# A change to a kernel

A Trainium2 kernel in raw Bass. Each change is traced through the code before it is run; then its result is given, and at the end why.

## The inputs

From the reference program:

~~~python
kernel_name = 'mk_prb_d1_jaxref_r8_e1c067'
~~~

The reference program's inputs, by name, type and shape:

~~~text
L0_attn_x: float32 [16, 256, 128]
L0_attn_Wq: float32 [128, 128]
L0_attn_bq: float32 [128]
L0_attn_Wk: float32 [128, 128]
L0_attn_bk: float32 [128]
L0_attn_Wv: float32 [128, 128]
L0_attn_bv: float32 [128]
L0_attn_gamma: float32 [128]
L0_attn_beta: float32 [128]
L0_ffn_rms_weight: float32 [128]
L0_ffn_gate_w: float32 [8, 128]
L0_ffn_w1: float32 [8, 448, 128]
L0_ffn_w2: float32 [8, 128, 448]
L0_ffn_w3: float32 [8, 448, 128]
~~~

## The kernel

This version passes the check below. Parts that the changes do not touch are left out, as marked.

~~~python
from contextlib import ExitStack
import concourse.bass as bass
from concourse import mybir
ALU = mybir.AluOpType
ACT = mybir.ActivationFunctionType
AXX = mybir.AxisListType.X
F32 = mybir.dt.float32
BF16 = mybir.dt.bfloat16
I32 = mybir.dt.int32
U32 = mybir.dt.uint32
P = 128
B, T, C = 16, 256, 128
NT = B * T // P
H, DH = 16, 8
NEG = -(2.0 ** 32)
SCALE = 1.0 / float(DH) ** 0.5
CH = 4
CT = NT // CH
HALF = NT // 2
PAIRS = [(0, 0), (1, 1), (2, 0), (0, 1), (1, 0), (0, 2)]
Q_RUNS = [(0, 0, 3), (3, 0, 2), (5, 0, 1)]
K_RUNS = 2
KROW = len(PAIRS) * DH
MROW = KROW + 1
ROWS = MROW + 2
HIGH12 = 0xFFFFF000
E_, I_ = 8, 448
IQ = I_ // 4
# ... lines 29 to 31 left out
SQRT_SEED = 532369198.0
class When:
    def __init__(self, turn, r, span):
        self.turn, self.r, self.span = turn, r, span
        self.par = r % 2
        whole = isinstance(turn, int) and turn == 0
        self.first = whole and r < 2
        self.first4 = whole and r < 4
        self.zero = whole and r == 0
    def number(self):
        return self.turn * self.span + self.r
    def all(self, per, k):
        return self.turn * (self.span * per) + (self.r * per + k)
    def before(self, per, k=None, n=1):
        return self.turn * (self.span * per) + ((self.r - n) * per + (per if k is None else k))
    def two_before(self, per, k):
        return self.before(per, k, 2)
    def own(self, per, back=0):
        return self.turn * (self.span // 2 * per) + ((self.r - back) // 2 + 1) * per
    def own4(self, per):
        return self.turn * per + per
def build(nc, x, wq, bq, wk, bk, wv, bv, gamma, beta, rms_w, gate_wt, w13, w2t, out, dbg):
    with ExitStack() as ctx:
        def sb(name, shape, dt=F32):
            return ctx.enter_context(nc.sbuf_tensor(name, shape, dt))
        def sem(name):
            return ctx.enter_context(nc.semaphore(name))
# ... lines 59 to 63 left out
        y_tok = nc.dram_tensor("y_tok", (2 * B * T + NM * ST, C), F32).ap()
        X = sb("X", [P, NT, C])
        XN = sb("XN", [P, NT, C])
        Z = sb("Z", [P, NT, C])
        XNT = sb("XNT", [C, NT * P])
        tmp = sb("tmp", [P, 2, 5, CT * C])
        quo, qhi, qlo, phh, plh = ([tmp[:, i, k, :].rearrange("p (t c) -> p t c", c=C) for i in range(2)]
                                   for k in range(5))
        flat = tmp[:].rearrange("p a k n -> p (a k n)")
        half = [flat[:, h * HALF * C:(h + 1) * HALF * C] for h in range(2)]
# ... lines 74 to 80 stand in the diff
        wq_s, wk_s, wv_s = sb("wq_s", [C, C]), sb("wk_s", [C, C]), sb("wv_s", [C, C])
        bq_s, bk_s, rmsw_s = sb("bq_s", [C, 1]), sb("bk_s", [C, 1]), sb("rmsw_s", [C, 1])
        gate_s, gatew = sb("gate_s", [C, 8]), sb("gatew", [C, 8])
        bv_s = sb("bv_s", [1, C])
        gam_b, bet_b = sb("gam_b", [P, C]), sb("bet_b", [P, C])
        ident, identb = sb("ident", [P, P]), sb("identb", [P, P], BF16)
        ones1 = sb("ones1", [1, P])
        zero, tick = sb("zero", [P, 1]), sb("tick", [P, 1])
        onesb = sb("onesb", [1, 2, T], BF16)
        mq = sb("mq", [P, 4, P], BF16)
        mk = sb("mk", [P, 4, P], BF16)
        mrow = sb("mrow", [NT, P], BF16)
# ... lines 93 to 95 left out
        part = [sb(f"part{i}", [P, 2, 3, T], BF16) for i in range(2)]
        QA2 = [sb(f"QA{i}", [P, H, T], BF16) for i in range(2)]
        KA2 = [sb(f"KA{i}", [P, H, T], BF16) for i in range(2)]
        QA, KA = ([pair[i // 2][64 * (i % 2):64 * (i % 2) + ROWS] for i in range(4)] for pair in (QA2, KA2))
        VA = [sb(f"VA{i}", [P, 2, H, 32]) for i in range(2)]
# ... lines 101 to 108 left out
        logit = sb("logit", [P, NT, 8])
# ... lines 110 to 119 left out
        tiles, ends, base = sb("tiles", [P, E_]), sb("ends", [P, E_]), sb("base", [P, E_])
# ... lines 121 to 133 left out
        lnr, lns = VA[0][:, 1].rearrange("p (s h) d -> p s (h d)", s=2)[:, :, 0:C], [sb(f"lns{i}", [P, 2]) for i in range(5)]
        E0 = ctx.enter_context(nc.psum_tensor("E0", [P, 4, T], F32))
        E1 = ctx.enter_context(nc.psum_tensor("E1", [P, 4, P], F32))
        MX = [ctx.enter_context(nc.psum_tensor(f"MX{i}", [P, 512], F32)) for i in range(2)]
        PV = ctx.enter_context(nc.psum_tensor("PV", [P, 2, T], F32))
        TR = ctx.enter_context(nc.psum_tensor("TR", [P, H, 32], F32))
        MI = ctx.enter_context(nc.psum_tensor("MI", [P, 512], F32))
        x_in = [sem(f"x_in{c}") for c in range(2)]
        w_in, c_in = sem("w_in"), sem("c_in")
# ... lines 143 to 148 stand in the diff
        t_neg, v_mrow, mask_out = sem("t_neg"), sem("v_mrow"), sem("mask_out")
        xnt_in = [sem(f"xnt_in{i}") for i in range(2)]
        part_out = [sem(f"part_out{i}") for i in range(2)]
        aug_in = [sem(f"aug_in{i}") for i in range(2)]
        m_in = [sem(f"m_in{i}") for i in range(2)]
        t_PJ, t_VB, t_MT = sem("t_PJ"), sem("t_VB"), sem("t_MT")
        t_E0, t_E1, t_MX, t_PV, t_TR = sem("t_E0"), sem("t_E1"), sem("t_MX"), sem("t_PV"), sem("t_TR")
        a_mt, a_qk, a_p0, a_p1, a_ot = sem("a_mt"), sem("a_qk"), sem("a_p0"), sem("a_p1"), sem("a_ot")
        v_V, v_max, v_O, v_oc = (sem("v_V"), sem("v_max"), sem("v_O"), sem("v_oc"))
        parts_made, m_made = sem("parts_made"), sem("m_made")
        g_rest, v_rest, g_xx = sem("g_rest"), sem("v_rest"), sem("g_xx")
        out_done = sem("out_done")
        zeroed, z_out = sem("zeroed"), sem("z_out")
        v_rrms, g_hn = sem("v_rrms"), sem("g_hn")
        v_rk, v_ln, y_in = sem("v_rk"), sem("v_ln"), [sem(f"y_in{c}") for c in range(4)]
        v_sel, t_rank, v_dlt, a_ex = sem("v_sel"), sem("t_rank"), sem("v_dlt"), sem("a_ex")
        v_slot = sem("v_slot")
        scat = sem("scat")
        slots_in = [sem(f"slots_in{i}") for i in range(4)]
        w_slot = [sem(f"w_slot{i}") for i in range(2)]
        w2_slot = [sem(f"w2_slot{i}") for i in range(2)]
        t_hT, v_hT, t_A, t_G, a_sg, v_uT = sem("t_hT"), sem("v_hT"), sem("t_A"), sem("t_G"), sem("a_sg"), sem("v_uT")
        t_o, a_o, t_eo, v_eo = sem("t_o"), sem("a_o"), sem("t_eo"), sem("v_eo")
        eo_out = [sem(f"eo_out{i}") for i in range(2)]
        g_tick, g_pad = sem("g_tick"), sem("g_pad")
# ... lines 174 to 176 left out
        N_AUG = 16 * (len(Q_RUNS) + K_RUNS + 1)
        def steps(eng, do):
            for t in range(-4, 3):
                do(lambda off: When((t + off) // 4, (t + off) % 4, 4), lambda off: 0 <= t + off < B, t)
            with eng.Fori(0, 2) as j:
                for s in range(3, 7):
                    do(lambda off: When(j + (s + off) // 4, (s + off) % 4, 4), lambda off: True, None)
            for t in range(11, 17):
                do(lambda off: When((t + off) // 4, (t + off) % 4, 4), lambda off: 0 <= t + off < B, t)
        FIRST_OF_DVE = 3
        def tile_steps(eng, do):
            for j in range(-2, 2):
                do(lambda off: When((j + off) // 4, (j + off) % 4, 4), lambda off: 0 <= j + off < NM, None)
# ... lines 190 to 196 stand in the diff
        def _(sp):
            for h in range(2):
                sl = slice(h * HALF, (h + 1) * HALF)
                sp.dma_start(X[:, sl, :], x_v[:, sl, :]).then_inc(x_in[h], 16)
            for dst, src in ((wq_s, wq), (wk_s, wk), (wv_s, wv), (gate_s, gate_wt)):
                sp.dma_start(dst[:], src).then_inc(w_in, 16)
            for dst, src in ((bq_s, bq), (bk_s, bk), (rmsw_s, rms_w)):
                sp.dma_start(dst[:], src.rearrange("(p o) -> p o", o=1)).then_inc(w_in, 16)
            sp.dma_start(bv_s[:], bv.rearrange("(o c) -> o c", o=1)).then_inc(w_in, 16)
            sp.dma_start(gam_b[:], gamma.partition_broadcast(P)).then_inc(w_in, 16)
            sp.dma_start(bet_b[:], beta.partition_broadcast(P)).then_inc(w_in, 16)
            sp.wait_ge(consts, N_CONST)
            for i in range(4):
# ... lines 210 to 212 left out
                for r in range(2):
                    sp.dma_start(KA[i][MROW + r:MROW + r + 1, :, :], minus).then_inc(c_in, 16)
            scr_m = scr_mask.rearrange("t p -> (t p)").rearrange("(o n) -> o n", o=1)
            def do(at, has, t):
# ... lines 217 to 219 left out
                if t == -3:
                    sp.wait_ge(v_mrow, 1)
                    sp.dma_start(scr_mask, mrow[:]).then_inc(mask_out, 16)
                    sp.wait_ge(mask_out, 16)
                if has(2):
# ... lines 225 to 227 left out
                    sp.dma_start(xnt[w.par][:], XNT[:, bass.ds(w.number() * T, T)]).then_inc(xnt_in[w.par], 16)
                if has(3):
                    w = at(3)
                    if not w.first4:
                        sp.wait_ge(t_E1, w.before(4, 4, n=4))
                    mine = scr_m[:, bass.ds(w.number() * T, T)]
                    sp.dma_start(KA[w.r][KROW:KROW + 1, :, :],
                                 mine.unsqueeze(1).broadcast_to([1, H, T])).then_inc(aug_in[w.par], 16)
                    sp.wait_ge(part_out[w.par], w.own(16))
                    part_rows = [scr[w.r, side].rearrange("c (d h) t -> (c d) h t", d=DH) for side in range(2)]
                    for n, c, k in Q_RUNS:
                        sp.dma_start(QA[w.r][n * DH:(n + k) * DH],
                                     part_rows[0][c * DH:(c + k) * DH]).then_inc(aug_in[w.par], 16)
                    kq = scr[w.r, 1].rearrange("c (d h) t -> c d (h t)", d=DH)
                    sp.dma_start(KA[w.r][0:4 * DH],
                                 part_rows[1][0:2 * DH].unsqueeze(0).broadcast_to([2, 2 * DH, H, T])
                                 .rearrange("r c h t -> r c (h t)")).then_inc(aug_in[w.par], 16)
                    sp.dma_start(KA[w.r][4 * DH:6 * DH], kq[0:3:2]).then_inc(aug_in[w.par], 16)
                if has(1):
                    w = at(1)
                    sp.wait_ge(m_made, w.all(1, 1))
                    for r in range(2):
                        sp.dma_start(QA[w.r][MROW + r:MROW + r + 1, :, :],
                                     mpart[:, r, :]).then_inc(m_in[w.par], 16)
                if has(4):
                    w = at(4)
                    sp.wait_ge(parts_made, w.all(1, 1))
                    sp.dma_start(scr[w.r].rearrange("s c u t -> u (s c) t"),
                                 part[w.par][:].rearrange("u s c t -> u (s c) t")).then_inc(part_out[w.par], 16)
# ... lines 257 to 259 left out
            def tile(at, has, settled):
                if has(2):
                    w = at(2)
                    expert = sp.value_load(tex[0:1, bass.ds(w.number(), 1)], min_val=0, max_val=E_ - 1)
                    if not w.first4:
                        sp.wait_ge(eo_out[w.par], w.own(32, back=4))
# ... lines 266 to 290 left out
        def _(pool):
# ... lines 292 to 313 left out
            nc.gpsimd.memset(VA[0][:, :, :, DH:DH + 1], 1.0).then_inc(consts, 1)
            nc.gpsimd.memset(VA[1][:, :, :, DH:DH + 1], 1.0).then_inc(consts, 1)
            nc.gpsimd.affine_select(out=ident[:], in_=ident[:], compare_op=ALU.is_equal, fill=0.0, base=0,
                                    pattern=[[-1, P]], channel_multiplier=1).then_inc(consts, 1)
            nc.gpsimd.affine_select(out=mq[:], in_=mq[:], compare_op=ALU.is_ge, fill=NEG, base=0,
                                    pattern=[[0, 4], [-1, P]], channel_multiplier=1).then_inc(consts, 1)
            nc.gpsimd.affine_select(out=mk[:], in_=mk[:], compare_op=ALU.is_ge, fill=NEG, base=0,
                                    pattern=[[0, 4], [1, P]], channel_multiplier=-1).then_inc(consts, 1)
            nc.gpsimd.affine_select(out=tri[:], in_=tri[:], compare_op=ALU.is_gt, fill=0.0, base=0,
# ... lines 323 to 331 stand in the diff
                    nc.gpsimd.tensor_tensor(o[c % 2], qlo[c % 2], st[n][:, sl].unsqueeze(2).broadcast_to([P, CT, C]),
                                            ALU.mult).then_inc(g_prod, 1)
            def do(at, has, t):
                if t is None or t >= FIRST_OF_DVE:
                    return
                if has(1):
                    w = at(1)
                    pool.wait_ge(a_mt, w.all(2, 2))
                    nc.gpsimd.tensor_tensor(mpart[:, 1, :], mfull[:], mpart[:, 0, :], ALU.subtract).then_inc(m_made, 1)
                w = at(4)
                pool.wait_ge(a_qk, w.all(4, 4))
                if not w.zero:
                    pool.wait_ge(parts_made, w.before(1))
                f, pt = qkf[w.par], part[w.par]
                nc.gpsimd.tensor_tensor(rest[:], f[:], pt[:, :, 0, :], ALU.subtract).then_inc(g_rest, 1)
                pool.wait_ge(g_rest, w.all(2, 1))
                nc.gpsimd.tensor_tensor(pt[:, :, 1, :], rest[:], zero[:].unsqueeze(2).broadcast_to([P, 2, T]),
                                        ALU.add).then_inc(g_rest, 1)
# ... lines 350 to 359 left out
            nc.gpsimd.tensor_tensor(HN[:, :, 0:C], XN[:], st["rrms"][:].unsqueeze(2).broadcast_to([P, NT, C]),
                                    ALU.mult).then_inc(g_hn, 1)
            pool.wait_ge(v_slot, 1)
            for i, wt in enumerate((wt1, wt2)):
# ... lines 364 to 367 left out
                nc.gpsimd.tensor_tensor(HN[:, :, C + 1:C + 2], wt[:].unsqueeze(2),
                                        zero[:].unsqueeze(2).broadcast_to([P, NT, 1]), ALU.add).then_inc(g_hn, 1)
                pool.wait_ge(g_hn, 3 + 2 * i)
                for t in range(NT):
                    nc.gpsimd.indirect_dma_start(
                        out=slots, out_offset=bass.IndirectOffsetOnAxis(ap=slot[i][:, t:t + 1], axis=0),
                        in_=HN[:, t, :], in_offset=None).then_inc(scat, 16)
            nc.gpsimd.tensor_tensor(X[:], X[:], XN[:], ALU.add).then_inc(g_xx, 1)
            def tile(at, has, settled):
                if has(-1):
                    w = at(-1)
                    pool.wait_ge(v_eo, w.all(1, 1))
                    nc.gpsimd.tensor_tensor(tick[:], zero[:], zero[:], ALU.add).then_inc(g_tick, 1)
                    for s in range(2):
                        nc.gpsimd.indirect_dma_start(
                            out=y_tok, out_offset=bass.IndirectOffsetOnAxis(
# ... lines 384 to 389 stand in the diff
                for q in range(2 * c, 2 * c + 2):
# ... lines 391 to 416 stand in the diff
                    if not (w.zero and g < 2):
                        act.wait_ge(t_PV, w.all(4, g - 1))
                    nc.scalar.activation(p0[g % 2][:], E0[:], ACT.Exp, scale=SCALE).then_inc(a_p0, 1)
                    act.wait_ge(t_E1, n)
                    nc.scalar.activation(p1[g % 2][:], E1[:], ACT.Exp, scale=SCALE).then_inc(a_p1, 1)
                def out_t(w, g):
# ... lines 423 to 425 left out
                    nc.scalar.copy(ot[w.par][:, g, :], PV[:, 0, :]).then_inc(a_ot, 1)
                if has(0):
                    exps(at(0), 0)
                if has(1):
                    w = at(1)
                    act.wait_ge(t_MT, w.all(1, 1))
                    if not w.zero:
                        act.wait_ge(m_made, w.before(1))
# ... lines 434 to 461 left out
            def tile(at, has, settled):
# ... lines 463 to 469 left out
                if has(0):
# ... lines 471 to 474 left out
                    nc.scalar.copy(oT[w.par], PV[:, 0, :]).then_inc(a_o, 1)
            tile_steps(act, tile)
        @block.vector
        def _(dve):
            seq = [0]
            def link(ins):
                seq[0] += 1
# ... lines 482 to 497 stand in the diff
                    link(nc.vector.reciprocal(u, y))
                    link(STT(v, a, 0.5, u, ALU.mult, ALU.mult))
                    link(STT(y, y, 0.5, v, ALU.mult, ALU.add))
            def root_exact(a, y):
                yh, yl, r, u, v = (st[n][:] for n in ("yh", "yl", "r", "u", "v"))
                link(TS(yh.bitcast(U32), y.bitcast(U32), HIGH12, None, ALU.bitwise_and))
                link(TT(yl, y, yh, ALU.subtract))
                link(TT(r, yh, yh, ALU.mult))
                link(TT(r, a, r, ALU.subtract))
                link(TT(v, yh, yl, ALU.mult))
                link(STT(r, v, -2.0, r, ALU.mult, ALU.add))
                link(TT(v, yl, yl, ALU.mult))
                link(TT(r, r, v, ALU.subtract))
                link(nc.vector.reciprocal(u, y))
                link(STT(r, r, 0.5, u, ALU.mult, ALU.mult))
                link(TT(y, y, r, ALU.add))
# ... lines 514 to 546 stand in the diff
                for i, p in enumerate((phh, qhi, plh, qlo)):
                    if i < 2:
                        dve.wait_ge(a_prod, (2 * c + 1 + i) * CT)
                    else:
                        dve.wait_ge(g_prod, 2 * c + i - 1)
# ... lines 552 to 568 stand in the diff
                                          half[h].rearrange("p (t c) -> p t c", c=C), AXX))
# ... lines 570 to 579 stand in the diff
                    dve.wait_ge(t_MT, w.two_before(1, 1))
                bank = MX[u % 2][:]
                if u < 4:
                    o, i = mx[w.par][:, 0, 4 * u:4 * u + 4], bank.rearrange("p (h k) -> p h k", h=4)
                else:
                    o, i = mx[w.par][:, 1, 2 * u - 8:2 * u - 6], bank.rearrange("p (h k) -> p h k", h=2)
                nc.vector.reduce_max(o, i, AXX).then_inc(v_max, 1)
            def attended(w, blk):
                dve.wait_ge(t_TR, w.all(2, blk + 1))
                tile = w.number() * 2 + blk
                k = blk * 4
                if blk == 0 and not w.zero:
                    dve.wait_ge(v_oc, w.before(8))
                TS(den[:], TR[:, :, DH], 1e-30, None, ALU.max).then_inc(v_oc, 1)
                dve.wait_ge(v_oc, w.all(8, k + 1))
                nc.vector.reciprocal(rden[:], den[:]).then_inc(v_oc, 1)
                dve.wait_ge(v_oc, w.all(8, k + 2))
                TS(den[:], rden[:], st["mask"][:, bass.ds(tile, 1)], None, ALU.mult).then_inc(v_oc, 1)
                dve.wait_ge(v_oc, w.all(8, k + 3))
                z = Z[:, bass.ds(tile, 1), :].rearrange("p o c -> p (o c)")
                TT(z.rearrange("p (h d) -> p h d", h=H), TR[:, :, 0:DH],
                   den[:].unsqueeze(2).broadcast_to([P, H, DH]), ALU.mult).then_inc(v_O, 1)
                dve.wait_ge(v_O, w.all(2, blk + 1))
# ... lines 603 to 608 stand in the diff
                for i in range(2):
                    link(nc.vector.reduce_max(top[i][:], lg, AXX))
                    link(TT(ohs[:], lg, wide_e(top[i][:]), ALU.is_equal))
                    link(TT(ohs[:], ohs[:], rank8[:].unsqueeze(1).broadcast_to([P, NT, E_]), ALU.mult))
                    link(nc.vector.reduce_max(first[:], ohs[:], AXX))
                    link(TT(oh[i][:], ohs[:], wide_e(first[:]), ALU.is_equal))
                    if i == 0:
                        link(STT(lg2[:], oh[0][:], -1e30, lg, ALU.mult, ALU.add))
                        lg = lg2[:]
                TT(sel[:], oh[0][:], oh[1][:], ALU.add).then_inc(v_sel, 1)
                TT(dlt[:], top[1][:], top[0][:], ALU.subtract).then_inc(v_dlt, 1)
            def rank():
                dve.wait_ge(v_rk, 1)
# ... lines 622 to 647 left out
            def do(at, has, t):
# ... lines 649 to 657 left out
                for u in range(12):
# ... lines 659 to 662 left out
                    if u == 5 and t == 1:
                        dve.wait_ge(v_logit, 1)
                        dve.wait_ge(t_rank, 1)
                        nc.vector.tensor_copy(rk[:].rearrange("p k t e -> p (k t e)"), MI[:]).then_inc(v_rk, 1)
                    if u == 5 and has(1) and (t is None or t >= FIRST_OF_DVE):
                        w = at(1)
                        dve.wait_ge(a_mt, w.all(2, 2))
                        dve.wait_ge(m_made, w.before(1))
                        TT(mpart[:, 1, :], mfull[:], mpart[:, 0, :], ALU.subtract).then_inc(m_made, 1)
                if has(4) and (t is None or t >= FIRST_OF_DVE):
                    w = at(4)
                    dve.wait_ge(a_qk, w.all(4, 4))
                    dve.wait_ge(parts_made, w.before(1))
                    f, pt = qkf[w.par], part[w.par]
                    n = 2 * (FIRST_OF_DVE + 4)
                    TT(rest[:], f[:], pt[:, :, 0, :], ALU.subtract).then_inc(v_rest, 1)
                    dve.wait_ge(v_rest, w.all(2, 1 - n))
                    TT(pt[:, :, 1, :], rest[:], zero[:].unsqueeze(2).broadcast_to([P, 2, T]),
# ... lines 681 to 686 stand in the diff
                    rank()
                if t == 2:
# ... lines 689 to 696 stand in the diff
                    dve.wait_ge(v_ln, w.all(N_LN, k[0]))
                tiles = bass.ds(w.number() * 2, 2)
                z = Z[:, tiles, :]
# ... lines 700 to 718 stand in the diff
                dve.wait_ge(a_sg, w.all(2, h + 1))
                dve.wait_ge(t_G, w.all(2, h + 1))
                if not w.first:
                    dve.wait_ge(t_o, w.two_before(1, 1))
                TT(uT[w.par][:, 2 * h:2 * h + 2, :], sg[h], MOE_G[h][0:IQ], ALU.mult).then_inc(v_uT, 1)
            def tile(at, has, settled):
                if has(1):
                    gated(at(1), 0)
                if has(-1):
                    w = at(-1)
                    dve.wait_ge(t_eo, w.all(1, 1))
                    if not w.first:
                        dve.wait_ge(eo_out[w.par], w.own(32, back=2))
                    if not w.zero:
# ... lines 733 to 738 stand in the diff
                    w = at(2)
                    dve.wait_ge(t_hT, w.all(1, 1))
# ... lines 741 to 748 stand in the diff
                dve.wait_ge(y_in[c], 32)
                link(TT(X[:, s, :], X[:, s, :], y1[:, s, :], ALU.add))
                TT(X[:, s, :], X[:, s, :], y2[:, s, :], ALU.add).then_inc(out_done, 1)
        @block.tensor
        def _(pe):
            mm = nc.tensor.matmul
# ... lines 755 to 762 stand in the diff
                        pe.wait_ge(a_turn, q - 1)
                    bank = E0[:, 2 * (q % 2):2 * (q % 2) + 2, :].rearrange("p a (b t) -> p (a b) t", t=P)
# ... lines 765 to 779 stand in the diff
                    pe.wait_ge(v_max, w.all(12, u - 1))
                blk = u // 4 > 0
                n = 2 if blk else 4
                width = 256 if blk else 128
                q0 = 128 if blk else 0
                for i in range(n):
                    h = (2 * (u - 4) if blk else 4 * u) + i
                    mm(bank[:, i * width:(i + 1) * width], q[0:KROW + 1, h, q0:q0 + P], k[0:KROW + 1, h, 0:width],
                       start=(i == 0), stop=False, skip_group_check=True)
                diag = bank[:].rearrange("p (h k) -> p h k", h=n)[:, :, width - P:width]
                mm(diag, identb[:], mq[:, 0:n, :], start=False, stop=True, skip_group_check=True).then_inc(t_MX, 1)
            def exp_scores(w, g):
                q, k = QA[w.r], KA[w.r]
                if g == 0:
                    pe.wait_ge(m_in[w.par], w.own(32))
                if not (w.zero and g == 0):
                    pe.wait_ge(a_p0, w.all(4, g))
                for half in range(2):
# ... lines 798 to 800 left out
                    last = mm(E0[:, 2 * half:2 * half + 2, 0:P], identb[:], mk[:, 0:2, :],
# ... lines 802 to 811 left out
            def weigh(w, g):
# ... lines 813 to 822 left out
                for i in range(4):
                    last = mm(o[32 * i:32 * i + 32, P:T], va[:, 1, 4 * g + i, :], p1[g % 2][:, i, :],
                              start=False, stop=True, skip_group_check=True)
                last.then_inc(t_PV, 1)
            def turn(w, blk):
# ... lines 828 to 831 left out
                for g in range(4):
                    last = nc.tensor.transpose(TR[:, 4 * g:4 * g + 4, :], ot[w.par][:, g, blk * P:(blk + 1) * P], ident[:])
                last.then_inc(t_TR, 1)
            def do(at, has, t):
                def maxima(*units):
                    if has(2):
                        w = at(2)
                        if 0 in units:
# ... lines 840 to 845 stand in the diff
                    w = at(1)
                    if has(3):
                        pe.wait_ge(a_qk, w.all(4, 12))
                    elif has(2):
                        pe.wait_ge(a_qk, w.all(4, 8))
                    else:
                        pe.wait_ge(a_qk, w.all(4, 4))
                    pe.wait_ge(xnt_in[w.par], w.own(16))
                    for s in range(2):
                        mm(MI[:, s * C:(s + 1) * C], xnt[w.par][:, s * P:(s + 1) * P], wv_s[:],
                           start=(s == 0), stop=False, skip_group_check=True)
                        last = mm(MI[:, s * C:(s + 1) * C], ones1[:], bv_s[:], start=False, stop=True,
                                  skip_group_check=True)
                    last.then_inc(t_VB, 1)
                maxima(0, 1)
                if has(1):
# ... lines 862 to 864 left out
                    for blk in range(2):
                        last = nc.tensor.transpose(MI[0:H, blk * P:(blk + 1) * P], mx[w.par][:, blk, :], ident[:])
# ... lines 867 to 874 left out
                if t == 1:
                    pe.wait_ge(v_sel, 1)
                    pe.wait_ge(a_mt, at(1).all(2, 2))
                    s2 = sel[:].rearrange("p t e -> p (t e)")
                    mm(MI[:, 0:T], tri[:], s2, start=True, stop=False, skip_group_check=True)
                    mm(MI[:, T:2 * T], onesm[:], s2, start=False, stop=True, skip_group_check=True).then_inc(t_rank, 1)
                maxima(5)
                if has(0):
                    exp_scores(at(0), 2)
                    weigh(at(0), 1)
# ... lines 885 to 902 stand in the diff
                    weigh(at(0), 2)
                maxima(9, 10)
                if has(0):
# ... lines 906 to 913 left out
            pe.wait_ge(a_mt, 2 * B)
            def hidden(w, h):
# ... lines 916 to 918 left out
                for q in range(2):
                    last = mm(MOE_E0[h][0:IQ, q, :], wt[:, 0, 2 * h + q, :], hT[w.par],
# ... lines 921 to 924 left out
                for q in range(2):
                    last = mm(MOE_G[h][0:IQ, q, :], wt[:, 1, 2 * h + q, :], hT[w.par],
                              start=(q == 0), stop=True, skip_group_check=True)
                last.then_inc(t_G, 1)
            def tile(at, has, settled):
# ... lines 930 to 934 left out
                if has(-1):
# ... lines 936 to 939 left out
                    for s in range(2):
                        last = nc.tensor.transpose(TR[:, 4 * s:4 * s + 4, :], oT[w.par][:, s * P:(s + 1) * P], ident[:])
# ... lines 942 to 944 left out
                if has(2):
# ... lines 946 to 949 left out
                    for s in range(2):
                        last = nc.tensor.transpose(MI[:, s * P:(s + 1) * P], hs[w.r][:, s, 0:C], ident[:])
                    last.then_inc(t_hT, 1)
                if has(0):
# ... lines 954 to 958 left out
                    for q in range(4):
                        last = mm(PV[:, 0, :], w2s[w.par][:, q, :], uT[w.par][:, q, :],
# ... lines 961 to 969 left out
    E, I, D = n["w1"].shape
# ... lines 971 to 989 left out
~~~

## The check

Each version is built for the chip and then run in the instruction-level simulator with its race detector on. The run must end, and the outputs must be finite and agree with the reference within bounds. A version can fail by a data race, a semaphore race, a deadlock, NaN or inf, wrong values, a read of memory that it has not written, or a refusal by the build. The simulator fills memory that was never written with NaN and refuses most reads of bytes that still belong to an earlier tile.

## Change 1, to the kernel above

~~~diff
--- before.py
+++ after.py
@@ -74,7 +74,7 @@
         HN = flat[:, 0:NT * ROW].rearrange("p (t c) -> p t c", c=ROW)
         pad = flat[:, 0:NM * ST // P * ROW].rearrange("p (n c) -> p n c", c=ROW)
         y1, y2 = (flat[:, k * NT * C:(k + 1) * NT * C].rearrange("p (t c) -> p t c", c=C) for k in range(2))
-        lanes = sb("lanes", [P, HALF, 16])
+        lanes = flat[:, 2 * HALF * C:2 * HALF * C + NT * 16].rearrange("p (t l) -> p t l", l=16)
         anew = Z[:].rearrange("p t c -> p (t c)")[:, 0:HALF * C]
         st = {n: sb("st_" + n, [P, NT]) for n in
               ("mean", "a", "y", "u", "v", "yh", "yl", "r", "sdh", "sdl", "rs", "mask", "neg", "rrms")}
@@ -143,6 +143,7 @@
         consts = sem("consts")
         v_chain = sem("v_chain")
         v_xn, v_gw, v_neg = sem("v_xn"), sem("v_gw"), sem("v_neg")
+        v_cen, g_sq, v_rs, a_quo, g_lo = sem("v_cen"), sem("g_sq"), sem("v_rs"), sem("a_quo"), sem("g_lo")
         v_split, a_prod, g_prod = sem("v_split"), sem("a_prod"), sem("g_prod")
         t_turn, a_turn, t_logit, v_logit, a_sq = (sem("t_turn"), sem("a_turn"), sem("t_logit"), sem("v_logit"),
                                                   sem("a_sq"))
@@ -190,7 +191,7 @@
             with eng.Fori(0, B // 2) as i:
                 for s in range(2, 6):
                     do(lambda off: When(i + (s + off) // 4, (s + off) % 4, 4), lambda off: True,
-                       When(i, (s - 2) // 2, 2) if s % 2 == 0 else None)
+                       (When(i, (s - 2) // 2, 2), s % 2))
             for j in range(2 * B + 2, NM + 1):
                 do(lambda off: When((j + off) // 4, (j + off) % 4, 4), lambda off: 0 <= j + off < NM, None)
         @block.sync
@@ -323,9 +324,14 @@
                                     pattern=[[1, P]], channel_multiplier=-1).then_inc(consts, 1)
             pool.wait_ge(consts, N_CONST + 6)
             nc.gpsimd.tensor_copy(identb[:], ident[:]).then_inc(consts, 1)
+            pool.wait_ge(v_cen, 1)
+            nc.gpsimd.tensor_tensor(half[0].rearrange("p (t c) -> p t c", c=C), XN[:, 0:HALF, :], XN[:, 0:HALF, :],
+                                    ALU.mult).then_inc(g_sq, 1)
             for c in range(CH):
                 sl = slice(c * CT, (c + 1) * CT)
                 pool.wait_ge(v_split, c + 1)
+                nc.gpsimd.tensor_tensor(qlo[c % 2], quo[c % 2], qhi[c % 2], ALU.subtract).then_inc(g_lo, 1)
+                pool.wait_ge(g_lo, c + 1)
                 for k, (o, n) in enumerate(((plh, "sdh"), (qlo, "sdl"))):
                     if k:
                         pool.wait_ge(g_prod, 2 * c + 1)
@@ -384,6 +390,7 @@
                                 ap=hs[w.r][:, s, C:C + 1].bitcast(I32), axis=0),
                             in_=eo[w.par][:, s, :], in_offset=None).then_inc(eo_out[w.par], 16)
             tile_steps(pool, tile)
+        TRM = TR[0:NT, 0:4, :].rearrange("p a b -> p (a b)")
         @block.scalar
         def _(act):
             def turned(c):
@@ -391,26 +398,47 @@
                     act.wait_ge(t_turn, q + 1)
                     nc.scalar.copy(XNT[:, q * 4 * P:(q + 1) * 4 * P],
                                    E0[:, 2 * (q % 2):2 * (q % 2) + 2, :]).then_inc(a_turn, 1)
-            for c in range(CH):
-                act.wait_ge(v_split, c + 1)
+            def quotient(c):
+                if c == 0:
+                    act.wait_ge(v_rs, 1)
+                if c >= 2:
+                    act.wait_ge(v_xn, c - 1)
+                for t in range(CT):
+                    n = c * CT + t
+                    nc.scalar.activation(quo[c % 2][:, t, :], XN[:, n, :], ACT.Copy,
+                                         scale=st["rs"][:, n:n + 1]).then_inc(a_quo, 1)
+            def products(c):
                 for k, (o, n) in enumerate(((phh, "sdh"), (qhi, "sdl"))):
                     if k:
                         act.wait_ge(a_prod, (2 * c + 1) * CT)
+                        act.wait_ge(g_lo, c + 1)
+                    else:
+                        act.wait_ge(v_split, c + 1)
                     for t in range(CT):
                         nc.scalar.activation(o[c % 2][:, t, :], qhi[c % 2][:, t, :], ACT.Copy,
                                              scale=st[n][:, c * CT + t:c * CT + t + 1]).then_inc(a_prod, 1)
-                if c:
-                    turned(c - 1)
-            turned(CH - 1)
-            act.wait_ge(t_neg, 1)
-            nc.scalar.copy(mrow[:], MI[0:NT, 0:P]).then_inc(v_mrow, 1)
-            for h in range(2):
-                if h == 0:
-                    act.wait_ge(v_xn, CH)
-                nc.scalar.activation(half[h], XN[:, h * HALF:(h + 1) * HALF, :].rearrange("p t c -> p (t c)"),
-                                     ACT.Square).then_inc(a_sq, 1)
-            act.wait_ge(w_in, 160)
             def do(at, has, t):
+                if t == -4:
+                    quotient(0)
+                    quotient(1)
+                    products(0)
+                    quotient(2)
+                    products(1)
+                    turned(0)
+                    quotient(3)
+                    products(2)
+                    turned(1)
+                    act.wait_ge(w_in, 160)
+                if t == -3:
+                    products(3)
+                    turned(2)
+                if t == -2:
+                    turned(3)
+                    for h in range(2):
+                        nc.scalar.activation(half[h], XN[:, h * HALF:(h + 1) * HALF, :].rearrange("p t c -> p (t c)"),
+                                             ACT.Square).then_inc(a_sq, 1)
+                    act.wait_ge(t_neg, 1)
+                    nc.scalar.copy(mrow[:], TRM).then_inc(v_mrow, 1)
                 def exps(w, g):
                     n = w.all(4, g + 1)
                     act.wait_ge(t_E0, n)
@@ -482,16 +510,17 @@
                 ins.then_inc(v_chain, 1)
                 dve.wait_ge(v_chain, seq[0])
             TT, TS, STT = nc.vector.tensor_tensor, nc.vector.tensor_scalar, nc.vector.scalar_tensor_tensor
-            def row_sum(src):
-                link(TT(lanes[:], src[:, :, 0:16], src[:, :, 16:32], ALU.add))
+            def row_sum(src, n):
+                ln = lanes[:, 0:n, :]
+                link(TT(ln, src[:, :, 0:16], src[:, :, 16:32], ALU.add))
                 for k in range(2, 8):
-                    link(TT(lanes[:], lanes[:], src[:, :, 16 * k:16 * k + 16], ALU.add))
-                l4 = lanes[:].rearrange("p t (a b l) -> p t a b l", a=2, b=2)
+                    link(TT(ln, ln, src[:, :, 16 * k:16 * k + 16], ALU.add))
+                l4 = ln.rearrange("p t (a b l) -> p t a b l", a=2, b=2)
                 for a in range(2):
                     link(TT(l4[:, :, a, 0, :], l4[:, :, a, 0, :], l4[:, :, a, 1, :], ALU.add))
                 link(TT(l4[:, :, 0, 0, :], l4[:, :, 0, 0, :], l4[:, :, 1, 0, :], ALU.add))
-                link(TT(lanes[:, :, 0:4:2], lanes[:, :, 0:4:2], lanes[:, :, 1:4:2], ALU.add))
-                link(TT(lanes[:, :, 0:1], lanes[:, :, 0:1], lanes[:, :, 2:3], ALU.add))
+                link(TT(ln[:, :, 0:4:2], ln[:, :, 0:4:2], ln[:, :, 1:4:2], ALU.add))
+                link(TT(ln[:, :, 0:1], ln[:, :, 0:1], ln[:, :, 2:3], ALU.add))
             def root(a, y, u, v, link):
                 link(TS(y.bitcast(I32), a.bitcast(I32), 0.5, SQRT_SEED, ALU.mult, ALU.add))
                 for _ in range(3):
@@ -514,33 +543,36 @@
             sv = {n: v[:] for n, v in st.items()}
             def wide(n, s):
                 return st[n][:, s].unsqueeze(2).broadcast_to([P, s.stop - s.start, C])
-            dve.wait_ge(w_in, 160)
-            TS(gatew[:], gate_s[:], rmsw_s[:, 0:1], None, ALU.mult).then_inc(v_gw, 1)
+            for h in range(2):
+                s = slice(h * HALF, (h + 1) * HALF)
+                cen = XN[:, s, :]
+                dve.wait_ge(x_in[h], 16)
+                row_sum(X[:, s, :], HALF)
+                link(TS(st["mean"][:, s], lanes[:, 0:HALF, 0], 1.0 / C, None, ALU.mult))
+                TT(cen, X[:, s, :], wide("mean", s), ALU.subtract).then_inc(v_cen, 1)
+            dve.wait_ge(v_cen, 2)
+            link(TT(half[1].rearrange("p (t c) -> p t c", c=C), cen, cen, ALU.mult))
             dve.wait_ge(zeroed, 2)
             for h in range(2):
-                s = slice(h * HALF, (h + 1) * HALF)
-                cen, sq = XN[:, s, :], half[h]
-                dve.wait_ge(x_in[h], 16)
-                row_sum(X[:, s, :])
-                link(TS(st["mean"][:, s], lanes[:, :, 0], 1.0 / C, None, ALU.mult))
-                link(TT(cen, X[:, s, :], wide("mean", s), ALU.subtract))
-                link(TT(half[h].rearrange("p (t c) -> p t c", c=C), cen, cen, ALU.mult))
-                link(nc.vector.tensor_tensor_scan(sq, anew, sq, 0.0, ALU.mult, ALU.add))
-                sw = half[h].rearrange("p (t w i) -> p t w i", w=4, i=32)[:, :, :, 31]
-                link(TT(st["a"][:, s], sw[:, :, 0], sw[:, :, 1], ALU.add))
-                for i in range(2, 4):
-                    link(TT(st["a"][:, s], st["a"][:, s], sw[:, :, i], ALU.add))
+                if h == 0:
+                    dve.wait_ge(g_sq, 1)
+                link(nc.vector.tensor_tensor_scan(half[h], anew, half[h], 0.0, ALU.mult, ALU.add))
+            sw = flat[:, 0:NT * C].rearrange("p (t w i) -> p t w i", w=4, i=32)[:, :, :, 31]
+            link(TT(sv["a"], sw[:, :, 0], sw[:, :, 1], ALU.add))
+            for i in range(2, 4):
+                link(TT(sv["a"], sv["a"], sw[:, :, i], ALU.add))
             link(TS(sv["a"], sv["a"], 1.0 / C, 1e-5, ALU.mult, ALU.add))
             root(sv["a"], sv["y"], sv["u"], sv["v"], link)
             root_exact(sv["a"], sv["y"])
-            link(nc.vector.reciprocal(sv["rs"], sv["y"]))
+            nc.vector.reciprocal(sv["rs"], sv["y"]).then_inc(v_rs, 1)
             link(TS(sv["sdh"].bitcast(U32), sv["y"].bitcast(U32), HIGH12, None, ALU.bitwise_and))
             link(TT(sv["sdl"], sv["y"], sv["sdh"], ALU.subtract))
             def split(c):
-                s, k = slice(c * CT, (c + 1) * CT), c % 2
-                link(TT(quo[k], XN[:, s, :], wide("rs", s), ALU.mult))
-                link(TS(qhi[k].bitcast(U32), quo[k].bitcast(U32), HIGH12, None, ALU.bitwise_and))
-                TT(qlo[k], quo[k], qhi[k], ALU.subtract).then_inc(v_split, 1)
+                k = c % 2
+                dve.wait_ge(a_quo, (c + 1) * CT)
+                if c >= 2:
+                    dve.wait_ge(v_xn, c - 1)
+                TS(qhi[k].bitcast(U32), quo[k].bitcast(U32), HIGH12, None, ALU.bitwise_and).then_inc(v_split, 1)
             def remainder(c):
                 s, k = slice(c * CT, (c + 1) * CT), c % 2
                 cen = XN[:, s, :]
@@ -552,17 +584,18 @@
                     link(TT(cen, cen, p[k], ALU.subtract))
                 link(TT(cen, cen, wide("rs", s), ALU.mult))
                 TT(cen, quo[k], cen, ALU.add).then_inc(v_xn, 1)
-                dve.wait_ge(v_xn, c + 1)
             split(0)
+            split(1)
             for c in range(CH):
-                if c + 1 < CH:
-                    split(c + 1)
                 remainder(c)
-            for h in range(2):
-                s = slice(h * HALF, (h + 1) * HALF)
-                row_sum(XN[:, s, :])
-                link(TS(st["mask"][:, s], lanes[:, :, 0], 0.0, None, ALU.not_equal))
+                if c + 2 < CH:
+                    split(c + 2)
+            dve.wait_ge(v_xn, CH)
+            row_sum(XN[:], NT)
+            link(TS(sv["mask"], lanes[:, :, 0], 0.0, None, ALU.not_equal))
             TS(sv["neg"], sv["mask"], 1.0, -NEG, ALU.subtract, ALU.mult).then_inc(v_neg, 1)
+            dve.wait_ge(w_in, 160)
+            TS(gatew[:], gate_s[:], rmsw_s[:, 0:1], None, ALU.mult).then_inc(v_gw, 1)
             for h in range(2):
                 dve.wait_ge(a_sq, h + 1)
                 link(nc.vector.reduce_sum(st["rrms"][:, h * HALF:(h + 1) * HALF],
@@ -570,10 +603,6 @@
             link(TS(sv["a"], sv["rrms"], 1.0 / C, 1e-6, ALU.mult, ALU.add))
             root(sv["a"], sv["y"], sv["u"], sv["v"], link)
             nc.vector.reciprocal(sv["rrms"], sv["y"]).then_inc(v_rrms, 1)
-            dve.wait_ge(v_rrms, 1)
-            dve.wait_ge(t_logit, 1)
-            TT(logit[:], E1[:, 0:2, :].rearrange("p a (t e) -> p (a t) e", e=E_),
-               st["rrms"][:].unsqueeze(2).broadcast_to([P, NT, E_]), ALU.mult).then_inc(v_logit, 1)
             def reduce(w, u):
                 dve.wait_ge(t_MX, w.all(12, u + 1))
                 if u == 0 and not w.first:
@@ -603,6 +632,11 @@
                 TT(z, z, XN[:, bass.ds(tile, 1), :].rearrange("p o c -> p (o c)"), ALU.add).then_inc(v_oc, 1)
             def wide_e(v):
                 return v.unsqueeze(2).broadcast_to([P, NT, E_])
+            def logits():
+                dve.wait_ge(v_rrms, 1)
+                dve.wait_ge(t_logit, 1)
+                TT(logit[:], E1[:, 0:2, :].rearrange("p a (t e) -> p (a t) e", e=E_),
+                   st["rrms"][:].unsqueeze(2).broadcast_to([P, NT, E_]), ALU.mult).then_inc(v_logit, 1)
             def choose():
                 dve.wait_ge(v_logit, 1)
                 lg = logit[:]
@@ -681,6 +715,8 @@
                        ALU.add).then_inc(v_rest, 1)
                     dve.wait_ge(v_rest, w.all(2, 2 - n))
                     TT(pt[:, :, 2, :], rest[:], pt[:, :, 1, :], ALU.subtract).then_inc(parts_made, 1)
+                if t == -1:
+                    logits()
                 if t == 0:
                     choose()
                 if t == 1:
@@ -689,8 +725,8 @@
                     place()
             steps(dve, do)
             N_LN = 21
-            def settle(w):
-                k = [0]
+            def settle(w, part):
+                k = [(0, 3, 10, 17)[part]]
                 def link(ins):
                     k[0] += 1
                     ins.then_inc(v_ln, 1)
@@ -700,19 +736,29 @@
                 mu, a, y, u, v = (x[:] for x in lns)
                 def wide(n):
                     return n.unsqueeze(2).broadcast_to([P, 2, C])
-                link(nc.vector.reduce_sum(mu, z, AXX))
-                link(TS(mu, mu, 1.0 / C, None, ALU.mult))
-                link(TT(z, z, wide(mu), ALU.subtract))
-                link(TT(lnr, z, z, ALU.mult))
-                link(nc.vector.reduce_sum(a, lnr, AXX))
-                link(TS(a, a, 1.0 / C, 1e-8, ALU.mult, ALU.add))
-                root(a, y, u, v, link)
-                link(nc.vector.reciprocal(u, y))
-                link(TT(z, z, wide(u), ALU.mult))
-                link(TT(z, z, gam_b[:].unsqueeze(1).broadcast_to([P, 2, C]), ALU.mult))
-                link(TT(z, z, bet_b[:].unsqueeze(1).broadcast_to([P, 2, C]), ALU.add))
-                link(TT(X[:, tiles, :], X[:, tiles, :], z, ALU.add))
-                assert k[0] == N_LN
+                def newton():
+                    link(nc.vector.reciprocal(u, y))
+                    link(STT(v, a, 0.5, u, ALU.mult, ALU.mult))
+                    link(STT(y, y, 0.5, v, ALU.mult, ALU.add))
+                if part == 0:
+                    link(nc.vector.reduce_sum(mu, z, AXX))
+                    link(TS(mu, mu, 1.0 / C, None, ALU.mult))
+                    link(TT(z, z, wide(mu), ALU.subtract))
+                if part == 1:
+                    link(TT(lnr, z, z, ALU.mult))
+                    link(nc.vector.reduce_sum(a, lnr, AXX))
+                    link(TS(a, a, 1.0 / C, 1e-8, ALU.mult, ALU.add))
+                    link(TS(y.bitcast(I32), a.bitcast(I32), 0.5, SQRT_SEED, ALU.mult, ALU.add))
+                    newton()
+                if part == 2:
+                    newton()
+                    newton()
+                    link(nc.vector.reciprocal(u, y))
+                if part == 3:
+                    link(TT(z, z, wide(u), ALU.mult))
+                    link(TT(z, z, gam_b[:].unsqueeze(1).broadcast_to([P, 2, C]), ALU.mult))
+                    link(TT(z, z, bet_b[:].unsqueeze(1).broadcast_to([P, 2, C]), ALU.add))
+                    link(TT(X[:, tiles, :], X[:, tiles, :], z, ALU.add))
             dve.wait_ge(g_xx, 1)
             dve.wait_ge(v_oc, 8 * B)
             def gated(w, h):
@@ -733,6 +779,8 @@
                         dve.wait_ge(g_tick, w.before(1))
                     TT(eo[w.par], TR[:, 0:8, :].rearrange("p (s a) b -> p s (a b)", s=2),
                        hs[w.r][:, :, C + 1:C + 2].broadcast_to([P, 2, C]), ALU.mult).then_inc(v_eo, 1)
+                if settled:
+                    settle(settled[0], 2 * settled[1])
                 if has(1):
                     gated(at(1), 1)
                 if has(2):
@@ -741,8 +789,8 @@
                     if not w.first:
                         dve.wait_ge(t_G, w.two_before(2, 2))
                     TS(hT[w.par], MI[:, 0:ST], rmsw_s[:, 0:1], None, ALU.mult).then_inc(v_hT, 1)
-                if settled is not None:
-                    settle(settled)
+                if settled:
+                    settle(settled[0], 2 * settled[1] + 1)
             tile_steps(dve, tile)
             for c in range(4):
                 s = slice(c * NT // 4, (c + 1) * NT // 4)
@@ -755,8 +803,7 @@
             pe.wait_ge(consts, N_CONST + 7)
             pe.wait_ge(w_in, 160)
             pe.wait_ge(c_in, 16 * 12)
-            pe.wait_ge(v_gw, 1)
-            for c in range(CH):
+            def turn_xn(c):
                 pe.wait_ge(v_xn, c + 1)
                 for q in range(2 * c, 2 * c + 2):
                     if q >= 2:
@@ -765,15 +812,13 @@
                     for i in range(4):
                         last = nc.tensor.transpose(bank[:, i, :], XN[:, 4 * q + i, :], ident[:])
                     last.then_inc(t_turn, 1)
-            pe.wait_ge(v_neg, 1)
-            nc.tensor.transpose(MI[0:NT, 0:P], st["neg"][:], ident[:]).then_inc(t_neg, 1)
-            pe.wait_ge(a_turn, 2 * CH)
-            lgs = E1[:, 0:2, :].rearrange("p a (t e) -> p (a t) e", e=E_)
-            for t in range(NT):
-                last = mm(lgs[:, t, :], XNT[:, t * P:(t + 1) * P], gatew[:], start=(t == 0), stop=True,
-                          skip_group_check=True)
-            last.then_inc(t_logit, 1)
-            pe.wait_ge(v_mrow, 1)
+            def route():
+                pe.wait_ge(v_gw, 1)
+                lgs = E1[:, 0:2, :].rearrange("p a (t e) -> p (a t) e", e=E_)
+                for t in range(NT):
+                    last = mm(lgs[:, t, :], XNT[:, t * P:(t + 1) * P], gatew[:], start=(t == 0), stop=True,
+                              skip_group_check=True)
+                last.then_inc(t_logit, 1)
             def max_unit(w, u):
                 q, k, bank = QA[w.r], KA[w.r], MX[u % 2]
                 if not (w.zero and u < 2):
@@ -840,6 +885,37 @@
                             pe.wait_ge(aug_in[w.par], w.own(N_AUG))
                         for u in units:
                             max_unit(w, u)
+                def project():
+                    if not has(4):
+                        return
+                    w = at(4)
+                    if has(1):
+                        pe.wait_ge(a_mt, at(1).all(2, 2))
+                    elif has(3):
+                        pe.wait_ge(a_qk, w.before(4))
+                    if t == 1:
+                        pe.wait_ge(v_rk, 1)
+                    tok = XNT[:, bass.ds(w.number() * T, T)]
+                    mm(MI[:, 0:T], wq_s[:], tok, start=True, stop=False, skip_group_check=True)
+                    mm(MI[:, T:2 * T], wk_s[:], tok, start=False, stop=True,
+                       skip_group_check=True).then_inc(t_PJ, 1)
+                if t == -4:
+                    turn_xn(0)
+                    turn_xn(1)
+                    pe.wait_ge(a_turn, 2)
+                    project()
+                if t == -3:
+                    turn_xn(2)
+                    project()
+                if t == -2:
+                    turn_xn(3)
+                    pe.wait_ge(a_turn, 4)
+                    project()
+                    pe.wait_ge(v_neg, 1)
+                    nc.tensor.transpose(TRM, st["neg"][:], ident[:]).then_inc(t_neg, 1)
+                if t == -1:
+                    pe.wait_ge(a_turn, 2 * CH)
+                    route()
                 if has(0):
                     exp_scores(at(0), 0)
                 if has(1):
@@ -885,18 +961,8 @@
                 maxima(6, 7)
                 if has(-1):
                     turn(at(-1), 1)
-                if has(4):
-                    w = at(4)
-                    if has(1):
-                        pe.wait_ge(a_mt, at(1).all(2, 2))
-                    elif has(3):
-                        pe.wait_ge(a_qk, w.before(4))
-                    if t == 1:
-                        pe.wait_ge(v_rk, 1)
-                    tok = XNT[:, bass.ds(w.number() * T, T)]
-                    mm(MI[:, 0:T], wq_s[:], tok, start=True, stop=False, skip_group_check=True)
-                    mm(MI[:, T:2 * T], wk_s[:], tok, start=False, stop=True,
-                       skip_group_check=True).then_inc(t_PJ, 1)
+                if t is None or t >= -1:
+                    project()
                 maxima(8)
                 if has(0):
                     exp_scores(at(0), 3)
~~~

### Trace

1. Hunks in order.
   - `lanes` becomes a window of `flat`.
   - New semaphores `v_cen, g_sq, v_rs, a_quo, g_lo`.
   - `settled` becomes a tuple (work, `s % 2`) for every step of the `Fori` loop.
   - Pool squares half 0 and forms `qlo`.
   - `TRM` is a view of `TR`.
   - ACT gains `quotient`; its prologue moves into `do` at t=-4, -3, -2.
   - `row_sum` takes n. The DVE prologue is reordered and loses the quotient and `qlo`; `gatew` moves later.
   - The logits move from before `steps` to the end of DVE's `do` at t=-1.
   - `settle` is cut into four parts.
   - PE: `turn_xn` and `route` move into `do`, and the projection there becomes `project`, called earlier in the step at t=-4, -3 and -2; the waits on `v_gw`, `a_turn` and `v_mrow` move or go.

2. `flat` layout in fp32 elements. `flat` holds 10240. half[0] is 0:2048, half[1] 2048:4096, lanes 4096:4608. With parity 0: quo 0:1024, qhi 1024:2048, qlo 2048:3072, phh 3072:4096, plh 4096:5120. Parity 1 starts at 5120. So lanes overlays plh[0] only. The first row sums finish in `link` chains before any split. The last one follows `dve.wait_ge(v_xn, CH)`, after remainder(2) read plh[0]. ACT's squares cover 0:4096 and miss lanes. Closed within the printed lines. The Pool setup lines and those that fill `pad` and wait before HN are left out.

3. Centring. For h=0 the subtract raises `v_cen` to 1 without a link. h=1 touches other columns of XN and mean, and lanes was last read by a linked op. Pool squares after `pool.wait_ge(v_cen, 1)`. DVE squares half 1 after `v_cen` 2, and scans half 0 after `g_sq` 1. The combined `sw` is [P,32,4] over 0:4096 and matches `sv["a"]`. `zeroed` is still waited for before `anew` is read; its producer is left out.

4. Is `rs` read before it lands? ACT waits `v_rs` 1. DVE's own read in `remainder` follows `a_quo`, which follows `v_rs`. Ordered.

5. The four chunks.
   - c=0: ACT writes quo[0] (a_quo 8). DVE masks qhi[0] (v_split 1). Pool writes qlo[0] (g_lo 1).
   - ACT's in-place qhi product waits `g_lo` c+1, so Pool has read qhi first. Pool's own in-place qlo product keeps its `g_prod` wait.
   - c=2: `act.wait_ge(v_xn, c - 1)` is v_xn 1, so remainder(0) has finished with quo[0]. split(2) waits v_xn 1 too, and Pool and ACT follow v_split 3.
   - c=3 is the same with v_xn 2.
   - Dropping `dve.wait_ge(v_xn, c + 1)` leaves remainders on separate chunks, and a split that reuses a buffer waits. No overlap.

6. Deadlock in the prologue?
   - ACT order is q0 q1 p0 q2 p1 turned0 q3 p2 turned1. q2 needs remainder(0), which needs p0 and Pool's two products. q3 needs remainder(1), which needs p1. p2 needs split(2). turned(1) needs PE's turn_xn(1), v_xn 2, and a_turn 2 from turned(0).
   - At t=-3, PE q=4,5 need a_turn 3,4, given by turned(1). products(3) needs v_split 4, and turned(2) follows v_xn 3.
   - At t=-2, q=6,7 need a_turn 5,6, given by turned(2).
   - SP's t=-3 wait for `v_mrow` is now met by ACT at t=-2. The printed PE, Pool and ACT lines before that copy wait for nothing from SP's later DMAs. No cycle.

7. Projection. w0 and w1 read XNT columns 0:512, w2 reads 512:768. `a_turn` 2 covers 0:1024 already at t=-4. MI reuse waits `a_qk` 4 at t=-3 and 8 at t=-2. Ordered.

8. Squares without `act.wait_ge(v_xn, CH)`. turned(3) waits t_turn 8, which PE gives after v_xn 4, so XN and the old chunk buffers are finished. DVE sums the squares after `a_sq`. Closed.

9. `TRM` is [32, 128] in one bank, and the transposed `neg` is [128, 32], so shapes agree. PE writes it after v_neg. ACT copies it after t_neg, before its w2 work. PE's value projection at t=-1 waits `a_qk` 12, which comes later on ACT's queue; the Trainium skill's PSUM page calls that queue strict FIFO. A TR write at t=0 or later is thus behind the copy.

10. `settle` counts. Part 0 runs 0 to 3. Part 1 adds 3+1+3 and reaches 10. Part 2 adds 3+3+1 and reaches 17. Part 3 adds 4 and reaches 21 = N_LN. Loop s=2 runs parts 0 and 1 on work 0, and s=3 runs parts 2 and 3 on work 0. Matches the starting offsets.

11. Logits and bank E1. PE at t=-1 writes `lgs` in E1 and raises `t_logit`. DVE reads E1 in `logits()`, placed after the twelve reduces of DVE's t=-1 step. The next PE use of E1 is `exp_scores(at(0), 0)` at t=0, printed as the first work of that step. Is it held until the DVE read ends?
   - Before, the logits read preceded every `reduce`, so any `v_max` wait put it ahead of PE's scores.
   - Now the last `v_max` wait at t=-1 is for w1 with u=11: 12 + 10 = 22. It covers reduces 0 to 9 of w1; reduces 10 and 11 and the logits come later on DVE.
   - For w0, g=0, the `a_p0` wait is skipped. `m_in[0]` at 32 comes from SP after `m_made` 1, made by Pool after `a_mt` 2. `a_mt` for w0 follows PE's transposes of w0's maxima, which need DVE's t=-2 reduces. None of this follows `logits()`.
   - DVE's later counts cannot help: w2's reduces need PE maxima units that stand after `exp_scores` in the same step.
   - `v_sel`, which follows the logits, is waited for by PE only at t=1.

12. It needs a `v_logit` wait, or some other order behind DVE's read. The printed PE lines have none. Part of `exp_scores` between its E0 and E1 work is left out, so a wait there cannot be excluded. No diff line adds one, and the earlier version had transitive order.

13. The consequence: PE's write and DVE's read meet in E1, with columns 0:256 of the bank shared. The PSUM page says TensorE and VectorE on one bank × quadrant collide, and that hardware does not arbitrate. The `m_in` DMA may usually make PE late, but lateness is not an order.

14. Weighing. The chunk pipeline, the aliasing and the settle split close on the printed waits. The open place is E1: the moved logits read lost the `v_max` chain that used to precede the first scores. The forecast is a data race on E1, first met at t=0, with the omitted lines of `exp_scores` as the remaining doubt.

Verdict before the run: it fails with a data race (chance of passing: 36 in 100).

### Result

The version failed with a semaphore race.

~~~text
SemaphoreRace: SP (I-102) increments semaphore 129:aug_in0 from 96 to 112 and is not ordered after PE (I-3807)'s wait for it >= 96, which can be met by SP (I-84) (incremented it to 32), SP (I-85) (incremented it to 48), SP (I-86) (incremented it to 64), SP (I-87) (incremented it to 80), SP (I-88) (incremented it to 96) and also by SP (I-85) (incremented it to 48), SP (I-86) (incremented it to 64), SP (I-87) (incremented it to 80), SP (I-88) (incremented it to 96) and this update: on hardware the wait may pass after either.
~~~

## Trying a fix

PE's `aug_in0` wait for 96 (`N_AUG` = 16 * 6) is for work 0, in `maxima` at t=-2. SP's I-84 to I-88 complete work 0's count; I-102, the 96 to 112 step, is work 2's mask DMA at t=-1. It has no wait of its own there. SP has passed only `parts_made` 3, which follows `a_qk` 12 and PE's third `t_PJ`. The change put that `project()` before `maxima` at t=-2, so none of these follows PE's wait. The repair can restore that order: run work 2's projection after `maxima(6, 7)`, which adds no semaphore. The same slip, a move that loses an implied order, may stand in trace step 11: the printed PE lines show no `v_logit` wait ahead of E1's scores at t=0.

~~~diff
--- before.py
+++ after.py
@@ -911,5 +911,4 @@
                     turn_xn(3)
                     pe.wait_ge(a_turn, 4)
-                    project()
                     pe.wait_ge(v_neg, 1)
                     nc.tensor.transpose(TRM, st["neg"][:], ident[:]).then_inc(t_neg, 1)
@@ -917,4 +916,6 @@
                     pe.wait_ge(a_turn, 2 * CH)
                     route()
+                if t == 0:
+                    pe.wait_ge(v_logit, 1)
                 if has(0):
                     exp_scores(at(0), 0)
@@ -962,5 +963,5 @@
                 if has(-1):
                     turn(at(-1), 1)
-                if t is None or t >= -1:
+                if t is None or t >= -2:
                     project()
                 maxima(8)
~~~

Work 2's `t_PJ` now follows PE's wait, so SP's later mask DMA does too. ACT copies `mrow` before it needs that projection, so SP can fill `aug_in0` and no cycle appears. `v_logit` needs only t=-1 work that PE has already issued, and orders E1's read before the scores. The main risk is a further fault in the left-out lines or in another moved stage that the first report hid; passing is more likely than not. Chance of passing: 72 in 100.

The patched version passed the check.

The pass confirms the `aug_in` order; it was not run on a chip. The first and third hunks cure the fault but give up the early place of work 2's projection in t=-2. That ACT waits for PE's third `t_PJ` before `a_qk` 12 stands in left-out lines; the pass agrees with it. The `v_logit` hunk was not tested alone, so E1's need for it is unproven. "SP has passed only `parts_made` 3" is false: it also waited for `part_out`, `v_mrow` and `mask_out`, none of which follows PE's wait. "`v_logit` needs only t=-1 work" is false: `v_rrms` rests on t=-2's squares.

## Why change 1 failed

The rule behind the message: an increment that a wait did not count must be ordered after that wait, or after the increments that it counted. Before the change the projection's late place on PE's queue put SP's increment after the wait. After the change it was ordered after neither.

A chip is exposed too (not run). The Trainium skill's DMA page says that completions are not FIFO and that in-flight DMAs sharing a semaphore can meet a wait early. PE could then read stale QA or KA rows.

The trace in hindsight. No step visited `aug_in`. Step 7 tested the moved `project()` for XNT columns and MI reuse, and closed with "Ordered." It assumed that projecting earlier could affect nothing but its own operands. The printed `if not w.first4`, which skips the `t_E1` wait for works 0 to 3, and `aug_in[w.par]`, which works 0 and 2 share, showed the gap. Step 6 asked of SP's waits whether a cycle arises, not which order they still imply.

Steps 11 to 14 put the failure on E1. The message names no E1 access. The patched version adds the `v_logit` wait together with the moved projection, so its pass does not tell whether the left-out lines already ordered E1. The verdict named the wrong kind of failure: the run reported a semaphore race. Whether a data race on E1 stood behind it is open. The count of 22 in step 11 is right. Step 2's "lanes overlays plh[0] only" is false: `y2` is 4096:8192 of `flat` and covers `lanes` too. The reported fault does not rest on it.

To carry over. When a producer is moved earlier on a queue, list the waits that stood before it, and for each semaphore shared by alternating works check whether the next work's first increment still follows the previous work's wait, or the increments which that wait counted, especially in first trips whose guards are skipped.
